# A change to a kernel

A Trainium2 kernel in raw Bass. Each change is traced through the code before it is run; then its result is given, and at the end why.

## The inputs

From the reference program:

~~~python
kernel_name = 'mk_decoder_preln_d1_seqx_r4_7ee32b'
~~~

The reference program's inputs, by name, type and shape:

~~~text
x: float32 [8, 512, 256]
ctx_1024: float32 [8, 512, 256]
L0_attn_Wq: float32 [16, 256, 16]
L0_attn_bq: float32 [16, 16]
L0_attn_Wk: float32 [16, 256, 16]
L0_attn_bk: float32 [16, 16]
L0_attn_Wv: float32 [16, 256, 16]
L0_attn_bv: float32 [16, 16]
L0_attn_Wo: float32 [256, 256]
L0_attn_bo: float32 [256]
L0_xattn_Wq: float32 [256, 256]
L0_xattn_bq: float32 [256]
L0_xattn_Wk: float32 [256, 256]
L0_xattn_bk: float32 [256]
L0_xattn_Wv: float32 [256, 256]
L0_xattn_bv: float32 [256]
L0_ffn_ln1_scale: float32 [256]
L0_ffn_ln1_shift: float32 [256]
L0_ffn_wq: float32 [256, 256]
L0_ffn_wk: float32 [256, 256]
L0_ffn_wv: float32 [256, 256]
L0_ffn_wo: float32 [256, 256]
L0_ffn_bo: float32 [256]
L0_ffn_ln2_scale: float32 [256]
L0_ffn_ln2_shift: float32 [256]
L0_ffn_gate_w: float32 [256, 8]
L0_ffn_w1: float32 [8, 256, 512]
L0_ffn_w2: float32 [8, 256, 512]
L0_ffn_w3: float32 [8, 512, 256]
~~~

## The kernel

This version passes the check below. Parts that the changes do not touch are left out, as marked.

~~~python
import math
from collections import Counter
from contextlib import ExitStack
import concourse.bass as bass
from concourse import mybir
ALU = mybir.AluOpType
ACT = mybir.ActivationFunctionType
AX_X = mybir.AxisListType.X
F32 = mybir.dt.float32
F32R = mybir.dt.float32r
BF16 = mybir.dt.bfloat16
I32 = mybir.dt.int32
U32 = mybir.dt.uint32
P = 128
NSEQ = 8
SEQ = 512
D = 256
KC = D // P
# ... lines 19 to 58 left out
PRO, FIRST, MID, LAST, DRAIN, TAIL = -1, 0, 1, NSEQ - 1, NSEQ, NSEQ + 1
def kind_of(c):
    return {-1: PRO, 0: FIRST, NSEQ - 1: LAST, NSEQ: DRAIN, NSEQ + 1: TAIL}.get(c, MID)
# ... lines 62 to 64 left out
def runs(kind, off):
    at = {PRO: -1, FIRST: 0, MID: 2, LAST: NSEQ - 1, DRAIN: NSEQ, TAIL: NSEQ + 1}[kind] + off
# ... lines 67 to 93 left out
ATT_HOOKS = {
# ... lines 95 to 105 left out
    (2, 1): [("mx1", 0, None), ("q0", 1, 0)],
# ... lines 107 to 162 left out
PARTS = ("q0", "k0", "q1", "k1")
# ... lines 164 to 166 left out
AHEAD_IN = 8 * 16
def attention_phase(nc, mem, rest, consts, x_sb, k_rows, values, name, w, x_dram=None, y_sb=None, out_dram=None, route=None, loads_ahead=()):
    first = x_dram is not None
# ... lines 170 to 174 left out
    with ExitStack() as ctx:
# ... lines 176 to 180 left out
        def sem(n):
            sems.append(nc.alloc_semaphore(name=f"{name}_{n}"))
            return sems[-1]
        def pair(n, shape):
            return [early(f"{n}_{part}", shape, F32R) for part in ("hi", "lo")]
        w_parts = [pair(n, [P, KC, D]) for n in ("wq", "wk", "wv")]
# ... lines 187 to 189 left out
        if not first:
            ln_scale, ln_shift = route["ln1_scale"], route["ln1_shift"]
# ... lines 192 to 197 left out
        hn = early("hn", [P, TT, D])
        assert mem.at == mem.start + HN_OFFSET + TT * D * 4
        ctx_tok = early("ctx_tok", [P, TT, D])
        probs = [early(f"probs{i}", [P, PT_OFF[TT]]) for i in range(2)]
        rest_both = sb("rest32", [P, 2, SEQ])
        rest32 = [rest_both[:, i, :] for i in range(2)]
        maxes = [sb(f"maxes{i}", [P, HG, TT]) for i in range(2)]
        max_parts = sb("max_parts", [P, P], BF16)
        max_rows = sb("max_rows", [2 * HG * TT, P], BF16)
        ctx_raw = sb("ctx_raw", [P, SEQ])
        bv_wide = ctx_raw[:, 0:KC * P].rearrange("p (c n) -> p c n", c=KC)
        sums = sb("sums", [P, TT, HG])
        if first:
            w_loaded = [probs[0][:, n * KC * D:(n + 1) * KC * D].rearrange("p (c n) -> p c n", c=KC) for n in range(3)]
        else:
            w_loaded, ahead_in = route["w_loaded"], route["ahead_in"]
        ctx_t = hn[:].rearrange("p t d -> p (t d)").rearrange("p (c n) -> p c n", c=KC)
        row_ps = [ctx.enter_context(nc.psum_tensor(f"{name}_row{i}", [P, SEQ], F32)) for i in range(ROW_BANKS)]
# ... lines 216 to 222 stand in the diff
        norm_done = ln_steps if first else sem("norm_done")
        part_high, mid_done, low_done = sem("part_high"), sem("mid_done"), sem("low_done")
        parts_out = [[sem(f"parts_out{i}{half}") for half in range(2)] for i in range(2)]
        rows_in = [sem(f"rows_in{g}") for g in range(NG)]
        row_scores, row_max = sem("row_scores"), sem("row_max")
        max_steps, max_out = sem("max_steps"), [sem(f"max_out{i}") for i in range(2)]
        max_in = [sem(f"max_in{g}") for g in range(NG)]
# ... lines 230 to 236 stand in the diff
        w_high, ht_high = sem("w_high"), sem("ht_high")
        bias_copied = None if first else sem("bias_copied")
        fold_steps = sem("fold_steps")
        QK_FOLDED, QK_BIAS, V_FOLDED, BIAS_DONE, FOLD_FULL = (0, 1, 0, 1, 2) if first else (1, 2, 3, 4, 5)
        stream_done, stream_out = (None, None) if first else (sem("stream_done"), sem("stream_out"))
        if not first:
            gate, ln2_scale, ln2_shift, next_row, row_of, one_hot, chosen = (
                route[n] for n in ("gate", "ln2_scale", "ln2_shift", "next_row", "row_of", "one_hot", "chosen"))
            logits, top, top_at, diff, ratio, expert_of, both, pair_w, base, picked, row_f = (
                route[n] for n in ("logits", "top", "top_at", "diff", "ratio", "expert_of", "both", "pair_w", "base", "picked", "row_f"))
            iota_e, iota_i, before_bf, ones_bf, ones, pad_at = (route[n] for n in ("iota_e", "iota_i", "before_bf", "ones_bf", "ones", "pad_at"))
            rstats, rmv, rvar, rroot, rneg = (route[n] for n in ("stats", "mv", "var", "root", "neg"))
            pad_row = ctx_raw[:, 0:ROW]
            made, set_up, route_steps, root_done, rows_normed, ratio_done = (
                sem(n) for n in ("made", "set_up", "route_steps", "root_done", "rows_normed", "ratio_done"))
            scattered = [sem(f"scattered{i}") for i in range(2)]
            pads_made, pads_done, pads_out, table_steps = (
                sem(n) for n in ("pads_made", "pads_done", "pads_out", "table_steps"))
# ... lines 255 to 259 left out
            def reached(b, step):
                return b * len(ROUTE_STEPS) + ROUTE_STEPS.index(step) + 1
# ... lines 262 to 277 left out
                back3 = (c, 0) if g == 3 else (c - 1, g + 1)
                pv = back3 if runs(kind, 0 if g == 3 else -1) else None
                yield g, row, key, pv
        def hooks(c, kind, g, step):
            for job, off, bank in table.get((g, step), []):
                if not first and c + off == 0 and job in AHEAD:
                    continue
                if 0 <= c + off < NSEQ and (job != "stats0" or c == -1):
                    turn = turns.before(c, job) if bank is not None else None
                    yield job, c + off, bank, turn
        def late_hooks(c, kind, g, at, lag, flush=True):
            if lag <= at < NU:
                yield from hooks(c, kind, g, at - lag)
            if at == (NU - 1 if flush else NU):
                for step in range(NU - lag, NU):
                    yield from hooks(c, kind, g, step)
        def tiles(c):
            return bass.ds(c * TT, TT)
# ... lines 296 to 302 stand in the diff
                def load_x(c, parity):
# ... lines 304 to 315 stand in the diff
                def store_parts(c, j, parity):
                    sp.wait_ge(low_done, c * 4 + (j + 1))
                    sp.dma_start(part_dram[parity, j].rearrange("s p t -> p s t"), parts[j][:]).then_inc(parts_out[parity][j // 2], 16)
                def load_rows(c, g, parity):
                    wait_apart(sp, parts_out[parity][g // 2], (c - parity) * 16 + 32, passed["sp"])
                    wait(sp, key_scores, ((c - 1) * NG + (g + 1)) * NU)
                    for rows, order, j0 in ((q_rows, QROWS, 0), (k_rows, KROWS, 1)):
                        src = part_dram[parity, j0 + g // 2 * 2]
                        for r, part in enumerate(order):
                            sp.dma_start(rows[g][r * DK:(r + 1) * DK, :, :],
                                         src[part, (g % 2) * 64:(g % 2) * 64 + 64, :].rearrange("(h d) t -> d h t", h=HG)
                                         ).then_inc(rows_in[g], 16)
                def load_low(e):
                    for i in range(2):
                        wait_apart(sp, scattered[i], (e + 2 - i) // 2 * 2 * TT * 16, passed["sp"])
                    sp.dma_start(route["out_w"][1][:, e].bitcast(F32).rearrange("p c n -> p (c n)"),
                                 out_split_dram[e, :, 1]).then_inc(low_in, 16)
                def body(c, kind, parity):
                    if first and kind in (PRO, FIRST):
                        for b in range(2, 4) if kind == PRO else range(4, NSEQ):
                            wait(sp, x_in[b % 2], b // 2 * 16)
                            load_x(b, b % 2)
                    for g, row, key, pv in slots(c, kind):
                        if (c, g) == (NSEQ, 1):
                            for dst, src, loaded in loads_ahead:
                                sp.dma_start(dst, src).then_inc(loaded, 16)
                        for step in range(NU):
# ... lines 343 to 360 left out
                            for job, b, bank, turn in late_hooks(c, kind, g, step, LAG_STORE, flush=False):
                                if job in PARTS:
                                    store_parts(b, PARTS.index(job), 1 - parity)
# ... lines 364 to 367 left out
                        for job, b, bank, turn in late_hooks(c, kind, g, NU, LAG_STORE, flush=False):
                            if job in PARTS:
                                store_parts(b, PARTS.index(job), 1 - parity)
# ... lines 371 to 380 left out
            def _(pe):
# ... lines 382 to 429 left out
                    if sem_ is not None:
                        mm.then_inc(sem_, 1)
                def fold_shift(which):
                    pe.wait_ge(ahead_in, AHEAD_IN)
                    for n in which:
                        for k in range(KC):
                            for kc in range(KC):
                                mm = pe.matmul(ctx_ps[:, n * KC + k:n * KC + k + 1], w_loaded[n][:, kc, k * P:(k + 1) * P],
                                               ln_shift[:, kc:kc + 1], start=(kc == 0), stop=(kc == KC - 1), skip_group_check=True)
                    mm.then_inc(fold_steps, 1)
                def body(c, kind, parity):
                    if kind == FIRST and first:
                        pe.wait_ge(ones_done, NG)
                    for g, row, key, pvg in slots(c, kind):
                        if kind == PRO and g == 2 and not first:
                            fold_shift((0, 1))
                        if kind == PRO and g == 3 and not first:
                            pe.wait_ge(fold_steps, QK_BIAS)
# ... lines 448 to 455 stand in the diff
                        for step in range(NU):
                            if row:
                                rows_unit(*row, step)
                            if key:
                                key_unit(*key, step)
                            if pvg and step in PV_AT:
                                pv(*pvg, PV_AT[step], parity if g == 3 else 1 - parity)
                            for job, b, bank, turn in hooks(c, kind, g, step):
                                if bank is None:
                                    continue
                                out, full = misc_ps[bank], misc_full[bank]
                                wait(pe, misc_free[bank], turn)
                                k = int(job[2]) if len(job) == 3 else int(job[1])
                                if job[:2] == "rt":
                                    pe.wait_ge(rows_normed, (b + 1) * 2)
                                    transposes(out, [rows_of(b)[:, t, k * P:(k + 1) * P] for t in range(TT)], full)
                                elif job == "gt0":
                                    pe.wait_ge(misc_free[1], turns.before(c, "rt1") + 1)
# ... lines 474 to 478 left out
                                elif job == "cn0":
                                    pe.wait_ge(made, 3)
                                    pe.wait_ge(route_steps, reached(b, "chosen"))
                                    flat = chosen[:].rearrange("p t e -> p (t e)")
                                    pe.matmul(out[:, 0:TT * E_N], before_bf[:], flat, start=True, stop=False, skip_group_check=True)
                                    for t in range(TT):
                                        for at in range(t + 1, TT + 1):
                                            mm = pe.matmul(out[:, at * E_N:(at + 1) * E_N], ones_bf[:], chosen[:, t, :], start=False,
                                                           stop=(t == TT - 1), skip_group_check=True)
                                    mm.then_inc(full, 1)
                                elif job[:2] == "ut":
                                    pe.wait_ge(ctx_out, b * NG + (k + 1))
                                    transposes(out, [ctx_raw[:, t * P:(t + 1) * P] for t in range(TT)], full)
                                elif job[:2] == "mt":
                                    pe.wait_ge(max_steps, (b * NG + (k + 1)) * 2)
                                    pe.transpose(out[:].bitcast(BF16)[:, 0:P], max_parts[:], ident_bf[:]).then_inc(full, 1)
                                elif job[:2] == "ht":
                                    if k == 0:
                                        wait(pe, ln_steps, (b + 1 - FROM) * LN_ALL)
# ... lines 498 to 504 stand in the diff
                                    split_product(out[:], lambda kc, i: wt[i][:, kc, k * P:(k + 1) * P], lambda kc, i: ht[i][:, kc, :], full)
                                elif job[0] == "v":
                                    for t in range(2):
                                        split_product(out[:, t * D:(t + 1) * D], lambda kc, i: ht[i][:, kc, (2 * k + t) * P:(2 * k + t + 1) * P],
                                                      lambda kc, i: w_parts[2][i][:, kc, :], full if t == 1 else None)
                                elif job[:2] == "ct":
                                    transposes(out, [ctx_tok[:, t, k * P:(k + 1) * P] for t in range(TT)], full)
                                elif job[:2] == "wo":
                                    if k == 0:
                                        pe.wait_ge(misc_free[1], turns.before(c, "ct1") + 1)
                                    for t in range(2):
                                        product(out[:, t * D:(t + 1) * D], lambda kc: ctx_t[:, kc, (2 * k + t) * P:(2 * k + t + 1) * P],
                                                lambda kc: wo[:, kc, :], full if t == 1 else None)
                each_body(pe, body, last)
            @block.scalar
            def _(act):
# ... lines 521 to 531 stand in the diff
                            ins = act.activation(w_parts[n][0][:, kc, :], w_loaded[n][:, kc, :], ACT.Copy, scale=ln_scale[:, kc:kc + 1])
                    ins.then_inc(w_high, 1)
                def exp_unit(c, g, u):
                    kt, heads = KEY_UNITS[u]
                    n = SEQ - kt * P
                    if u == 0:
                        wait(act, pv_done, c * NG + (g - 1))
                    act.wait_ge(key_scores, (c * NG + g) * NU + (u + 1))
                    at = PT_OFF[kt] + heads[0] * n
                    act.activation(probs[g % 2][:, at:at + len(heads) * n], key_ps[(u + g) % 2][:, 0:len(heads) * n],
# ... lines 542 to 547 stand in the diff
                            for job, b, bank, turn in late_hooks(c, kind, g, step, LAG_ACT):
                                if job in ("nm0", "nm1"):
                                    act.wait_ge(root_done, (b + 1) * 2)
                                    for t in (0, 1) if job == "nm0" else (2, 3):
                                        row = rows_of(b)[:, t, 0:D]
                                        ins = act.activation(row, row, ACT.Identity, scale=rroot[:, t:t + 1], bias=rneg[:, t:t + 1])
                                    ins.then_inc(rows_normed, 1)
                                elif job == "ratio":
                                    act.wait_ge(route_steps, reached(b, "diff"))
                                    act.activation(ratio[:], diff[:], ACT.Exp).then_inc(ratio_done, 1)
                                if bank is None or job[:2] in ("ut", "wo", "gt", "cn"):
                                    continue
                                k = int(job[2]) if len(job) == 3 else int(job[1])
                                act.wait_ge(misc_full[bank], turn + 1)
                                src, free = misc_ps[bank], misc_free[bank]
                                if job[:2] == "rt":
                                    act.wait_ge(low_done, min(c + 1, NSEQ) * 4)
                                    act.activation(route_ht(k)[:], src[:], ACT.Identity, scale=ln2_scale[:, k:k + 1],
                                                   bias=ln2_shift[:, k:k + 1]).then_inc(free, 1)
# ... lines 567 to 575 left out
                                else:
                                    j = PARTS.index(job)
                                    if kind == PRO and job == "q0":
# ... lines 579 to 610 left out
            def _(dve):
                dve.memset(max_parts[:], 0.0).then_inc(setup_done, 1)
                if first:
# ... lines 614 to 616 left out
                    ins.then_inc(setup_done, 1)
                dve.wait_ge(setup_done, MEMSETS)
# ... lines 619 to 635 left out
                def ln_apply(b, n, src, dst):
                    dve.wait_ge(rstd_done, b * POWS + (n + 1))
                    for t in range(TT):
                        ins = dve.tensor_scalar(dst(t), src(t), mv[:, t, 0:1], rstd[:, t:t + 1], ALU.subtract, ALU.mult)
                    ins.then_inc(norm_done, 1)
                def split(b, bank, turn, j):
                    dve.wait_ge(part_high, b * 4 + (j + 1))
                    wait(dve, low_done, b * 4 + (j - 1))
                    dve.scalar_tensor_tensor(out=rest32[j % 2][:], in0=misc_ps[bank][:], scalar=bias[:, j % 2, j // 2:j // 2 + 1],
                                             in1=parts[j][:, 0, :], op0=ALU.add, op1=ALU.subtract).then_inc(misc_free[bank], 1)
                def max_to_parts(b, g):
# ... lines 647 to 652 left out
                    dve.tensor_tensor(max_parts[:, m:2 * m], mflat, max_parts[:, 0:m], ALU.subtract).then_inc(max_steps, 1)
                def off_two(c, b):
                    return b == c - 2
                def route_job(c, b, job):
# ... lines 657 to 668 left out
                    elif job == "rs2":
# ... lines 670 to 675 left out
                        dve.tensor_scalar(rneg[:], rmv[:, :, 0], -1.0, None, ALU.mult)
# ... lines 677 to 686 left out
                    elif job == "top_at":
# ... lines 688 to 691 left out
                        dve.tensor_tensor(diff[:], top[:, :, 1], top[:, :, 0], ALU.subtract).then_inc(route_steps, 1)
# ... lines 693 to 718 left out
                    elif job == "second":
                        after("first")
                        dve.tensor_tensor(pair_w[:, :, 1], pair_w[:, :, 0], ratio[:], ALU.mult).then_inc(route_steps, 1)
                    elif job == "scaled":
                        after("second")
                        dve.tensor_tensor(picked[:], one_hot[:], pair_w[:].unsqueeze(3).to_broadcast([P, TT, 2, E_N]),
                                          ALU.mult).then_inc(route_steps, 1)
# ... lines 726 to 728 left out
                    elif job == "picked":
                        dve.wait_ge(misc_free[0], turns.before(c, "cn0") + 1)
                        for k in range(2):
                            ins = dve.tensor_tensor(picked[:, :, k, :], one_hot[:, :, k, :], base[:], ALU.mult)
# ... lines 733 to 740 left out
                def make_table():
# ... lines 742 to 759 left out
                    done(dve.scalar_tensor_tensor(out=padded[:], in0=iota_e[:], scalar=-float(REGION), in1=nrow[:], op0=ALU.mult, op1=ALU.add))
                    done(dve.tensor_scalar(padded[:], padded[:], float(P - 1), None, ALU.add))
                    done(dve.tensor_copy(padded_i[:], padded[:]))
                    shift = P.bit_length() - 1
                    done(dve.tensor_scalar(padded_i[:], padded_i[:], shift, None, ALU.logical_shift_right))
                    done(dve.tensor_copy(n_tiles[:], padded_i[:]))
                    done(dve.tensor_tensor_scan(tiles_upto[:], ones[:], n_tiles[:], 0.0, ALU.mult, ALU.add))
                    done(dve.tensor_tensor(passed_tile, iota_t.unsqueeze(2).to_broadcast([1, MT + 1, E_N]),
                                           tiles_upto[0:1, :].unsqueeze(1).to_broadcast([1, MT + 1, E_N]), ALU.is_ge))
                    done(dve.tensor_scalar(padded[:], n_tiles[:], -float(P), float(REGION), ALU.mult, ALU.add))
                    done(dve.tensor_tensor(skipped, passed_tile, padded[0:1, :].unsqueeze(1).to_broadcast([1, MT + 1, E_N]), ALU.mult))
                    done(dve.tensor_reduce(tile_f, skipped, AX_X, ALU.add))
                    done(dve.scalar_tensor_tensor(out=tile_f, in0=iota_t, scalar=float(P), in1=tile_f, op0=ALU.mult, op1=ALU.add))
                    done(dve.tensor_scalar(tile_f, tile_f, float(PAD_TILE), None, ALU.min))
                    done(dve.tensor_copy(tile_row[:], tile_f))
                    done(dve.tensor_reduce(tile_f, passed_tile, AX_X, ALU.add))
                    done(dve.tensor_scalar(tile_f, tile_f, float(E_N - 1), None, ALU.min))
                    done(dve.tensor_copy(tile_expert[:], tile_f))
                if not first:
                    dve.wait_ge(made, 1)
                    dve.tensor_copy(iota_e[:], iota_i[:]).then_inc(set_up, 1)
                    dve.wait_ge(set_up, 1)
# ... lines 782 to 801 stand in the diff
                        if kind == PRO and g == (1 if first else 3):
                            if not first:
                                dve.wait_ge(fold_steps, V_FOLDED)
                                dve.tensor_copy(bias[:, 2, :], ctx_ps[:, 2 * KC:3 * KC]).then_inc(bias_copied, 1)
                                dve.wait_ge(bias_copied, 1)
                            dve.tensor_copy(bv_wide, bias[:, 2, :].unsqueeze(2).to_broadcast([P, KC, P])).then_inc(fold_steps, 1)
                        if kind == PRO and g == 3:
                            dve.wait_ge(fold_steps, FOLD_FULL)
                            dve.wait_ge(consts_in, C_ALL)
                            dve.tensor_tensor(bo_row[:], ctx_ps[:, 0:D], bo_row[:], ALU.add).then_inc(setup_done, 1)
                        for step in range(NU):
                            if row:
                                qt, heads = ROW_UNITS[step]
                                n = (qt + 1) * P
                                dve.wait_ge(row_scores, (c * NG + g) * NU + (step + 1))
                                dve.tensor_reduce(maxes[g % 2][:, heads[0]:heads[-1] + 1, qt],
                                                  row_ps[step % ROW_BANKS][:, 0:len(heads) * n].rearrange("p (h n) -> p h n", n=n),
                                                  AX_X, ALU.max, negate=True).then_inc(row_max, 1)
                            for job, b, bank, turn in late_hooks(c, kind, g, step, LAG_SPLIT):
                                if job in PARTS:
                                    split(b, bank, turn, PARTS.index(job))
                                elif job[:2] == "ht":
                                    k = int(job[2])
                                    dve.wait_ge(ht_high, b * 2 + (k + 1))
                                    dve.tensor_tensor(ht[1][:, k, :], misc_ps[bank][:], ht[0][:, k, :], ALU.subtract).then_inc(misc_free[bank], 1)
                            for job, b, bank, turn in hooks(c, kind, g, step):
# ... lines 828 to 844 left out
                                elif job == "norm1" and kind == PRO:
                                    ln_apply(b, 0, xt, lambda t: hn[:, t, :])
                                elif job[:2] == "ut":
# ... lines 848 to 852 left out
                                    dve.tensor_tensor(
                                        ctx_tok[:, :, k * HG * DK:(k + 1) * HG * DK].rearrange("p t (h n) -> p t h n", h=HG),
                                        src[:, :, :, 0:DK], sums[:].unsqueeze(3).to_broadcast([P, TT, HG, DK]),
                                        ALU.mult).then_inc(misc_free[bank], 1)
# ... lines 857 to 873 left out
            def _(pool):
# ... lines 875 to 887 left out
                def make_places():
                    pool.wait_ge(setup_done, MEMSETS + 3)
                    pool.wait_ge(fold_steps, V_FOLDED)
                    pool.iota(y_sb[:, :, PLACE].bitcast(I32), pattern=[[P, NT]], base=0, channel_multiplier=1).then_inc(made, 1)
                def route_job(c, b, job):
                    if job == "root":
# ... lines 894 to 896 left out
                        pool.tensor_tensor(rneg[:], rneg[:], rroot[:], ALU.mult).then_inc(root_done, 1)
# ... lines 898 to 911 left out
                def body(c, kind, parity):
                    for g, row, key, pvg in slots(c, kind):
                        if kind == PRO and g == 3 and not first:
# ... lines 915 to 917 left out
                        for step in range(NU):
# ... lines 919 to 926 left out
                            for job, b, bank, turn in hooks(c, kind, g, step):
                                if not first and b == c - 2:
                                    route_job(c, b, job)
                                elif job == "norm1":
                                    pool.wait_ge(ln_steps, (b - FROM) * LN_ALL + 3)
                                    pool.tensor_tensor(rstd[:], var_eps[:], minus_half[:].to_broadcast([P, TT]), ALU.pow).then_inc(rstd_done, 1)
                                    if kind != PRO:
                                        pool.tensor_tensor(hn[:], x_sb[:, tiles(b), :], mv[:, :, 0:1].to_broadcast([P, TT, D]),
                                                           ALU.subtract).then_inc(less_mean, 1)
                                elif job == "norm2" and kind != PRO:
                                    pool.wait_ge(rstd_done, (b - FROM) * POWS + 1)
                                    pool.wait_ge(less_mean, b)
                                    dst = hn[:] if first else y_sb[:, tiles(b), 0:D]
                                    pool.tensor_tensor(dst, hn[:], rstd[:].unsqueeze(2).to_broadcast([P, TT, D]), ALU.mult).then_inc(norm_done, 1)
                                elif job == "norm3" and not first:
                                    pool.wait_ge(rstd_done, (b - FROM) * POWS + 1)
                                    pool.tensor_tensor(var2[:], mv[:, :, 1], rstd[:], ALU.mult).then_inc(rstd_done, 1)
                                    pool.wait_ge(rstd_done, (b - FROM) * POWS + 2)
                                    pool.tensor_tensor(var2[:], var2[:], rstd[:], ALU.mult).then_inc(rstd_done, 1)
# ... lines 946 to 951 left out
                                    pool.tensor_tensor(hn[:], y_sb[:, tiles(b), 0:D], rstd2[:].unsqueeze(2).to_broadcast([P, TT, D]),
                                                       ALU.mult).then_inc(ln_steps, 1)
                                elif job == "bias":
                                    pool.wait_ge(setup_done, MEMSETS + 3 + 1)
# ... lines 956 to 959 left out
                            for job, b, bank, turn in late_hooks(c, kind, g, step, LAG_SPLIT):
                                if job in PARTS:
                                    j = PARTS.index(job)
# ... lines 963 to 965 left out
                                    pool.tensor_tensor(parts[j][:, 2, :], rest32[j % 2][:], parts[j][:, 1, :], ALU.subtract).then_inc(low_done, 1)
# ... lines 967 to 972 left out
    passed = {e: ctx.enter_context(nc.semaphore(f"passed_{e}")) for e in ("sp", "dve", "pool", "act")}
# ... lines 974 to 989 left out
CROSS_HOOKS = {
# ... lines 991 to 998 left out
    (3, 0): [("q0", 1, 1)],
# ... lines 1000 to 1010 left out
def cross_phase(nc, mem, rest, consts, x_sb, y_sb, w, ctx_dram, past_sems, w_hidden, w_out, split_dram, out_split_dram, route, w_next):
    ident, minus_half = consts["ident"], consts["minus_half"]
    with ExitStack() as ctx:
# ... lines 1014 to 1018 left out
        def psum(n, count):
            return [ctx.enter_context(nc.psum_tensor(f"cross_{n}{i}", [P, SEQ], F32)) for i in range(count)]
        def sem(n):
            return ctx.enter_context(nc.semaphore(f"cross_{n}"))
# ... lines 1023 to 1025 left out
        route["w_loaded"] = w_rows
        w_turned = [pair(f"{n}_turned", [P, KC, D]) for n in ("wq", "wk", "wv")]
# ... lines 1028 to 1045 left out
        bias_in, w_full, w_high, w_ready = sem("bias_in"), sem("w_full"), sem("w_high"), sem("w_ready")
# ... lines 1047 to 1054 left out
        BIAS_ALL = 3 * 16
        WHOLE, HALVES = 4, 3
# ... lines 1057 to 1087 left out
        with nc.Block() as block:
            @block.sync
            def _(sp):
                for src, dst in ((w["bq"], bq), (w["bk"], bk)):
                    sp.dma_start(dst[:], src.rearrange("(c p) -> p c", p=P),
                                 allow_slow_non_contiguous=True).then_inc(bias_in, 16)
                sp.dma_start(bv_row[:], w["bv"].rearrange("(o n) -> o n", o=1).to_broadcast([P, D])).then_inc(bias_in, 16)
                def load_whole(n):
                    wait(sp, whole_low, n - WHOLE + 1)
                    src = chunk_at(n)[0]
                    dst = whole[n % WHOLE]
                    if len(src.shape) == 3:
                        dst = dst.rearrange("p (c d) -> p c d", c=2)
                    sp.dma_start(dst, src).then_inc(whole_in[n % WHOLE], 16)
                def store_halves(n):
                    sp.wait_ge(whole_low, n + 1)
                    for k, dst in enumerate(chunk_at(n)[1]):
                        sp.dma_start(dst, halves[n % HALVES][k].bitcast(F32)).then_inc(halves_out[n % HALVES], 16)
                def load_ahead():
                    sp.wait_ge(w_full, 3)
                    for src, dst in zip((w_next["wq"], w_next["wk"], w_next["wv"]), w_rows):
                        sp.dma_start(dst, src.rearrange("(c p) n -> p c n", p=P)).then_inc(route["ahead_in"], 16)
                    for n in ("ln1_scale", "ln1_shift", "ln2_scale", "ln2_shift"):
                        sp.dma_start(route[n][:], w_next[n].rearrange("(c p) -> p c", p=P),
                                     allow_slow_non_contiguous=True).then_inc(route["ahead_in"], 16)
                    sp.dma_start(route["gate"][:], w_next["gate_w"].rearrange("(c p) n -> p c n", p=P)).then_inc(route["ahead_in"], 16)
# ... lines 1114 to 1129 left out
            def _(pe):
# ... lines 1131 to 1145 left out
                def body(c, kind, parity):
                    for qt, score, turn_, out_ in slots(c, kind):
                        for step in range(CROSS_STEPS):
                            if step == 0 and score:
                                n = c * TT + qt
                                if qt == 0:
                                    for need in ("q0", "q1", "k0", "k1"):
# ... lines 1153 to 1204 left out
            def _(act):
                for n, src in enumerate((misc_ps[0], misc_ps[1], score_ps[0])):
                    act.wait_ge(w_full, n + 1)
                    act.activation(w_turned[n][0][:].rearrange("p c n -> p (c n)"), src[:], ACT.Copy).then_inc(w_high, 1)
                act.wait_ge(bias_in, BIAS_ALL)
                def body(c, kind, parity):
                    for qt, score, turn_, out_ in slots(c, kind):
                        for step in range(CROSS_STEPS):
# ... lines 1213 to 1221 left out
                            for job, b, bank, turn in hooks(c, kind, qt, step):
# ... lines 1223 to 1232 left out
                                else:
                                    dst, bias = (q_t, bq) if job[0] == "q" else (k_t, bk)
                                    act.activation(dst[1 - parity][0][:, k, :], src[:], ACT.Identity, bias=bias[:, k:k + 1]).then_inc(high, 1)
# ... lines 1236 to 1241 left out
            def _(dve):
                def low(out, src, high):
                    return dve.tensor_tensor(out, src, high, ALU.subtract)
                for n, src in enumerate((misc_ps[0], misc_ps[1], score_ps[0])):
                    dve.wait_ge(w_high, n + 1)
                    hi, lo = (part[:].rearrange("p c n -> p (c n)") for part in w_turned[n])
                    low(lo, src[:], hi).then_inc(w_ready, 1)
                def body(c, kind, parity):
                    for qt, score, turn_, out_ in slots(c, kind):
                        for step in range(CROSS_STEPS):
                            if step == 0 and score:
# ... lines 1253 to 1256 left out
                                dve.tensor_scalar(minus_max[:, qt % 2:qt % 2 + 1], row_max[:, qt % 2:qt % 2 + 1], -1.0, None, ALU.mult).then_inc(minus_done, 1)
# ... lines 1258 to 1262 left out
                            if step == 2 and out_:
# ... lines 1264 to 1271 left out
                                dve.scalar_tensor_tensor(out=xs, in0=out_ps[:, 0:D], scalar=inv_sums[:, oq:oq + 1], in1=xs,
                                                         op0=ALU.mult, op1=ALU.add).then_inc(out_free, 1)
                            for job, b, bank, turn in hooks(c, kind, qt, step):
# ... lines 1275 to 1285 left out
                                elif job == "norm":
                                    dve.wait_ge(rstd_done, b + 1)
                                    for t in range(TT):
                                        ins = dve.tensor_scalar(hn[:, t, :], xt(t), mv[:, t, 0:1], rstd[:, t:t + 1], ALU.subtract, ALU.mult)
                                    ins.then_inc(ln_steps, 1)
                                else:
# ... lines 1292 to 1300 left out
                                    else:
                                        dst, bias = (q_t, bq) if job[0] == "q" else (k_t, bk)
                                        hi, lo = (part[:, k, :] for part in dst[1 - parity])
                                        ins = dve.scalar_tensor_tensor(out=lo, in0=src[:], scalar=bias[:, k:k + 1], in1=hi, op0=ALU.add,
                                                                       op1=ALU.subtract)
                                    ins.then_inc(misc_free[bank], 1)
                        if (c, qt) in NEXT_STATS:
                            next_stats(NEXT_STATS.index((c, qt)))
                        if (c, qt) == NEXT_MEAN:
                            next_mean()
                        if (c, qt) in NEXT_NORM:
                            next_norm(NEXT_NORM.index((c, qt)))
# ... lines 1313 to 1323 left out
                def next_norm(t):
                    if t == 0:
                        dve.wait_ge(ahead_powers, 1)
                    dve.tensor_scalar(y_sb[:, t, 0:D], x_sb[:, t, :], next_mv[:, t, 0:1], next_root[:, t:t + 1],
                                      ALU.subtract, ALU.mult).then_inc(ahead_steps, 1)
                each_body(dve, body)
            @block.gpsimd
            def _(pool):
                nc.clear_and_free_semaphores(past_sems)
                pool.wait_ge(bias_in, BIAS_ALL)
                def body(c, kind, parity):
# ... lines 1335 to 1338 left out
                    for qt in range(TT):
# ... lines 1340 to 1343 left out
                        if runs(kind, 0):
                            for n in chunks_of(c * TT + qt):
                                pool.wait_ge(whole_high, n + 1)
                                pool.tensor_tensor(halves[n % HALVES][1], whole[n % WHOLE], halves[n % HALVES][0], ALU.subtract).then_inc(whole_low, 1)
# ... lines 1348 to 1351 left out
                def next_powers():
# ... lines 1353 to 1355 left out
                    pool.tensor_tensor(var2[:], next_mv[:, :, 1], next_root[:], ALU.mult).then_inc(ahead_powers, 1)
                    pool.wait_ge(ahead_powers, 2)
                    pool.tensor_tensor(var2[:], var2[:], next_root[:], ALU.mult).then_inc(ahead_powers, 1)
# ... lines 1359 to 1362 left out
                def next_rows():
# ... lines 1364 to 1366 left out
                    pool.tensor_tensor(next_hn[:], y_sb[:, 0:TT, 0:D], rstd2[:].unsqueeze(2).to_broadcast([P, TT, D]), ALU.mult)
                each_body(pool, body)
def make_route(nc, ctx, mem):
# ... lines 1370 to 1373 left out
    return dict(
# ... lines 1375 to 1387 left out
        ahead_in=ctx.enter_context(nc.semaphore("ahead_in")), cross_w_in=ctx.enter_context(nc.semaphore("cross_w_in")),
        cross_ctx_in=[ctx.enter_context(nc.semaphore(f"cross_ctx_in{i}")) for i in range(2)])
def expert_phase(nc, mem, consts, y_sb, route, sorted_dram, out_rows):
    ident = consts["ident"]
    hidden_w = route["hidden"]
    tile_expert, tile_row, ln_scale, ln_shift = (route[n] for n in ("tile_expert", "tile_row", "ln2_scale", "ln2_shift"))
    mem = mem.again()
    with ExitStack() as ctx:
        def sb(n, shape, dt=F32):
            return [mem.take(f"expert_{n}{i}", shape, dt) for i in range(2)]
        def psum(n, count):
            return [ctx.enter_context(nc.psum_tensor(f"expert_{n}{i}", [P, HID], F32)) for i in range(count)]
        def sem(n):
            return ctx.enter_context(nc.semaphore(f"expert_{n}"))
# ... lines 1402 to 1431 left out
        with nc.Block() as block:
# ... lines 1433 to 1502 left out
            def _(act):
                def step(j, k, m):
# ... lines 1505 to 1508 left out
                    if turn is not None:
                        act.wait_ge(turned, turn + 1)
                        for kc in range(KC):
                            ins = act.activation(turned_rows[:, kc, :], turn_ps[0][:, kc * P:(kc + 1) * P], ACT.Identity,
                                                 scale=ln_scale[:, kc:kc + 1], bias=ln_shift[:, kc:kc + 1])
# ... lines 1514 to 1521 left out
            def _(dve):
                def step(j, k, m):
                    turn, hid, out = parts(j)
                    if out is not None:
                        dve.wait_ge(ht_high, out + 1)
                        dve.tensor_tensor(hidden_t[1][:].rearrange("p c n -> p (c n)"), ht_ps[0][:],
                                          hidden_t[0][:].rearrange("p c n -> p (c n)"), ALU.subtract).then_inc(ht_done, 1)
                    if turn is not None:
                        dve.wait_ge(rows_high, turn + 1)
                        dve.tensor_tensor(rows_t[1][k][:], turned_rows, rows_t[0][k][:], ALU.subtract).then_inc(rows_low, 1)
                    if hid is not None:
# ... lines 1533 to 1535 left out
                        dve.tensor_tensor(hidden[:], b_ps[h][:], hidden[:], ALU.mult).then_inc(hidden_done, 1)
                    if out is not None:
# ... lines 1538 to 1541 left out
                        dve.tensor_scalar(result[k][:], out_ps[k][:, 0:D], meta[m][:, bass.ds(e + 1, 1)], None, ALU.mult).then_inc(result_done, 1)
                each_tile(dve, -2, step)
def decoder_layer(nc, a, out_dram):
    with ExitStack() as ctx:
# ... lines 1546 to 1558 left out
        split_dram = nc.dram_tensor("split_weights", (E_N, P, 2, 2, KC, HID), F32).ap()
        out_split_dram = nc.dram_tensor("split_out_weights", (E_N, P, 2, HC * D), F32).ap()
# ... lines 1561 to 1566 left out
        loads_ahead = [(dst, a["L0_xattn_" + n].rearrange("(c p) n -> p c n", p=P), route["cross_w_in"])
                       for n, dst in zip(("Wq", "Wk", "Wv"), cross_w_rows)]
        loads_ahead += [(dst, a["ctx_1024"][i].rearrange("(t p) d -> p t d", p=P), route["cross_ctx_in"][i])
                        for i, dst in enumerate(cross_ctx_rows)]
        past_sems = attention_phase(nc, early, rest, consts, x_sb, k_rows, values, "self", {n: a["L0_attn_" + m] for n, m in dict(
            wq="Wq", wk="Wk", wv="Wv", wo="Wo", bq="bq", bk="bk", bv="bv", bo="bo").items()}, x_dram=a["x"], loads_ahead=loads_ahead)
        cross_phase(nc, early, rest, consts, x_sb, y_sb, {n: a["L0_xattn_" + m] for n, m in dict(
            wq="Wq", wk="Wk", wv="Wv", bq="bq", bk="bk", bv="bv").items()}, a["ctx_1024"], past_sems, (a["L0_ffn_w1"], a["L0_ffn_w2"]), a["L0_ffn_w3"], split_dram, out_split_dram, route,
            {n: a["L0_ffn_" + n] for n in ("wq", "wk", "wv", "ln1_scale", "ln1_shift", "ln2_scale", "ln2_shift", "gate_w")})
# ... lines 1576 to 1578 left out
_INS = ["x", "ctx_1024"] + ["L0_attn_" + n for n in ("Wq", "bq", "Wk", "bk", "Wv", "bv", "Wo", "bo")] + [
    "L0_xattn_" + n for n in ("Wq", "bq", "Wk", "bk", "Wv", "bv")] + [
    "L0_ffn_" + n for n in ("ln1_scale", "ln1_shift", "wq", "wk", "wv", "wo", "bo", "ln2_scale", "ln2_shift", "gate_w", "w1", "w2", "w3")]
# ... lines 1582 to 1596 left out
~~~

## The check

Each version is built for the chip and then run in the instruction-level simulator with its race detector on. The run must end, and the outputs must be finite and agree with the reference within bounds. A version can fail by a data race, a semaphore race, a deadlock, NaN or inf, wrong values, a read of memory that it has not written, or a refusal by the build. The simulator fills memory that was never written with NaN and refuses most reads of bytes that still belong to an earlier tile. The race detector takes semaphore waits and drains, with what follows from them, as order. Queue order serves between TensorE's matmuls and transposes, except in the row-tile case below; on another engine it does not order a compute instruction's write after an earlier compute instruction's read, whatever the distance. It also counts as data races, when nothing orders them, two engines on one PSUM bank and 32-partition quadrant, reads included; two matmuls from different row tiles of one tiling mode into one bank and quadrant; and two Pool instructions in which different Q7 cores both read or both write the same 16 partitions, the cores being counted from each operand's start partition. A wait on an engine's compute instruction covers its earlier compute instructions. Most reads of SBUF or PSUM bytes last written under another tensor's name are refused, padding included.

## Change 1, to the kernel above

~~~diff
--- before.py
+++ after.py
@@ -216,7 +216,7 @@
         key_ps = [ctx.enter_context(nc.psum_tensor(f"{name}_key{i}", [P, SEQ], F32)) for i in range(2)]
         ctx_ps = ctx.enter_context(nc.psum_tensor(f"{name}_ctx", [P, SEQ], F32))
         misc_ps = [ctx.enter_context(nc.psum_tensor(f"{name}_misc{i}", [P, SEQ], F32)) for i in range(2)]
-        weights_in, consts_in = sem("weights_in"), sem("consts_in")
+        weights_in, bias_in, consts_in = [sem(f"{n}_in") for n in ("wq", "wk", "wv")] if first else None, sem("bias_in"), sem("consts_in")
         x_in = [sem(f"x_in{i}") for i in range(2)] if first else None
         setup_done, ones_done = sem("setup_done"), sem("ones_done")
         ln_steps, rstd_done, resid_done, less_mean = sem("ln_steps"), sem("rstd_done"), sem("resid_done"), sem("less_mean")
@@ -230,7 +230,7 @@
         key_scores, exp_done, mask_done = sem("key_scores"), sem("exp_done"), sem("mask_done")
         pv_done, ctx_out, sums_done = sem("pv_done"), sem("ctx_out"), sem("sums_done")
         LN_ALL, POWS, FROM = (4, 1, 0) if first else (4, 5, 1)
-        W_ALL, C_ALL = (16 * 6, 16 * 5) if first else (0, 16 * 2)
+        W_ALL, BIAS_ALL, C_ALL = 16 * KC, 16 * 3, 16 * 2
         MEMSETS = 2 if first else 1
         passed = consts["passed"]
         misc_full, misc_free = [sem(f"misc_full{i}") for i in range(2)], [sem(f"misc_free{i}") for i in range(2)]
@@ -296,7 +296,7 @@
         def load_head_weights(eng, n):
             for kc in range(KC):
                 eng.dma_start(w_loaded[n][:, kc, :].rearrange("p (h k) -> p h k", h=H),
-                              w[("wq", "wk", "wv")[n]][:, kc * P:(kc + 1) * P, :].rearrange("h p k -> p h k")).then_inc(weights_in, 16)
+                              w[("wq", "wk", "wv")[n]][:, kc * P:(kc + 1) * P, :].rearrange("h p k -> p h k")).then_inc(weights_in[n], 16)
         with nc.Block() as block:
             @block.sync
             def _(sp):
@@ -304,12 +304,12 @@
                     sp.dma_start(x_sb[:, tiles(c), :],
                                  x_dram[bass.ds(c, 1), :, :].rearrange("o (t p) d -> p (o t) d", p=P)).then_inc(x_in[parity], 16)
                 def load_column(dst, src):
-                    sp.dma_start(dst, src, allow_slow_non_contiguous=True).then_inc(consts_in, 16)
+                    sp.dma_start(dst, src, allow_slow_non_contiguous=True).then_inc(bias_in, 16)
                 if first:
                     load_x(0, 0)
-                    load_head_weights(sp, 2)
                     for n, src in enumerate((w["bq"], w["bk"], w["bv"])):
                         load_column(bias[:, n, :], src.rearrange("(c g) k -> (g k) c", c=KC))
+                    load_head_weights(sp, 2)
                     load_x(1, 1)
                 sp.dma_start(wo[:], w["wo"].rearrange("(c p) n -> p c n", p=P)).then_inc(consts_in, 16)
                 sp.dma_start(bo_row[:], w["bo"].rearrange("(o n) -> o n", o=1).to_broadcast([P, D])).then_inc(consts_in, 16)
@@ -448,8 +448,7 @@
                             fold_shift((2,))
                         if kind == PRO and g == 3:
                             pe.wait_ge(fold_steps, BIAS_DONE)
-                            if not first:
-                                pe.wait_ge(consts_in, C_ALL)
+                            pe.wait_ge(consts_in, C_ALL)
                             product(ctx_ps[:, 0:D], lambda kc: bv_wide[:, kc, :], lambda kc: wo[:, kc, :], fold_steps)
                         if kind == FIRST and g == 3:
                             pe.wait_ge(setup_done, MEMSETS + 3 + 1)
@@ -498,7 +497,7 @@
                                     transposes(out, [hn[:, t, k * P:(k + 1) * P] for t in range(TT)], full)
                                 elif job[0] in "qk":
                                     if kind == PRO and job == "q0":
-                                        pe.wait_ge(setup_done, MEMSETS + 3)
+                                        pe.wait_ge(setup_done, MEMSETS + "qkv".index(job[0]) + 1)
                                     if job == "q0":
                                         pe.wait_ge(misc_free[1], turns.before(c, "ht1") + 1)
                                     wt = w_parts["qk".index(job[0])]
@@ -521,11 +520,11 @@
                 if first:
                     load_head_weights(act, 0)
                     load_head_weights(act, 1)
-                    act.wait_ge(weights_in, W_ALL)
                 else:
                     act.wait_ge(ahead_in, AHEAD_IN)
-                for n in range(3):
+                def high_weights(n):
                     if first:
+                        act.wait_ge(weights_in[n], W_ALL)
                         ins = act.activation(w_parts[n][0][:], w_loaded[n], ACT.Copy)
                     else:
                         for kc in range(KC):
@@ -542,6 +541,8 @@
                                    ACT.Exp, scale=DK ** -0.5).then_inc(exp_done, 1)
                 def body(c, kind, parity):
                     for g, row, key, pvg in slots(c, kind):
+                        if kind == PRO and g >= 1:
+                            high_weights(g - 1)
                         for step in range(NU):
                             if key:
                                 exp_unit(*key, step)
@@ -782,20 +783,20 @@
                     dve.tensor_scalar(next_row[0][:], iota_e[:], float(REGION), None, ALU.mult).then_inc(set_up, 1)
                 def body(c, kind, parity):
                     for g, row, key, pvg in slots(c, kind):
-                        if kind == PRO and g == 1:
+                        if kind == PRO and g >= 1:
+                            n = g - 1
+                            if not first and n == 0:
+                                dve.wait_ge(ahead_in, AHEAD_IN)
+                            dve.wait_ge(w_high, n + 1)
                             if first:
-                                dve.wait_ge(consts_in, C_ALL)
+                                ins = dve.tensor_tensor(w_parts[n][1][:], w_loaded[n], w_parts[n][0][:], ALU.subtract)
                             else:
-                                dve.wait_ge(ahead_in, AHEAD_IN)
-                            for n in range(3):
-                                dve.wait_ge(w_high, n + 1)
-                                if first:
-                                    ins = dve.tensor_tensor(w_parts[n][1][:], w_loaded[n], w_parts[n][0][:], ALU.subtract)
-                                else:
-                                    for kc in range(KC):
-                                        ins = dve.scalar_tensor_tensor(out=w_parts[n][1][:, kc, :], in0=w_loaded[n][:, kc, :], scalar=ln_scale[:, kc:kc + 1],
-                                                                       in1=w_parts[n][0][:, kc, :], op0=ALU.mult, op1=ALU.subtract)
-                                ins.then_inc(setup_done, 1)
+                                for kc in range(KC):
+                                    ins = dve.scalar_tensor_tensor(out=w_parts[n][1][:, kc, :], in0=w_loaded[n][:, kc, :], scalar=ln_scale[:, kc:kc + 1],
+                                                                   in1=w_parts[n][0][:, kc, :], op0=ALU.mult, op1=ALU.subtract)
+                            ins.then_inc(setup_done, 1)
+                            if first and n == 0:
+                                dve.wait_ge(bias_in, BIAS_ALL)
                         if kind == PRO and g == 2 and not first:
                             dve.wait_ge(fold_steps, QK_FOLDED)
                             dve.tensor_copy(bias[:, 0:2, :].rearrange("p n k -> p (n k)"), ctx_ps[:, 0:2 * KC]).then_inc(fold_steps, 1)
~~~

### Trace

1. Hunks in order.
- 216: `weights_in` becomes three semaphores when first, `bias_in` is new, `consts_in` stays.
- 230: `W_ALL=32`, `BIAS_ALL=48`, `C_ALL=32`.
- 296: weight DMAs increment `weights_in[n]`.
- 304: bias columns increment `bias_in`, and the wv load moves after them.
- 448: PE at PRO g 3 always waits on `consts_in`.
- 498: the q0 wait drops from `MEMSETS + 3` to `MEMSETS + "qkv".index(job[0]) + 1`.
- 521 and 541: ACT's high parts move from the prologue into PRO slots g 1, 2, 3.
- 782: DVE's low parts move likewise, one matrix per slot, and DVE waits on `bias_in` at g 1.

2. Do the DMA counts agree? KC = 256/128 = 2. `load_head_weights` issues 2 DMAs per n, so each `weights_in[n]` ends at 32 = `W_ALL`. There are three `load_column` calls, so `bias_in` ends at 48. The printed `wo` and `bo_row` DMAs give `consts_in` 32. The Trainium skill's DMA page says that only the full increment shows that the data landed. All three waits ask for the full total of their own group, so partial increments from different DMAs cannot meet them.

3. First phase, `bias` and `bv_wide`. DVE waits `bias_in >= 48` at g 1 and then makes `bv_wide`, which increments `fold_steps` to 1 = BIAS_DONE. PE at g 3 waits for this and for `consts_in >= 32`, so `wo` has landed before `product(ctx_ps[:, 0:D], ...)`. DVE's `bo_row` add waits FOLD_FULL = 2 and C_ALL. These reads are ordered. ACT's own wait before using `bias` in q0 stands in the left-out lines after `if kind == PRO and job == "q0":`, so it stays unsettled.

4. ACT to DVE per matrix. ACT runs `high_weights(0)` at g 1, `(1)` at g 2 and `(2)` at g 3, so `w_high` reaches 1, 2, 3. DVE at g 1, 2, 3 waits `w_high >= 1`, `2`, `3` and increments `setup_done` to MEMSETS+1, +2, +3. The pairs match. The middle trip g 2 is the wk matrix on both engines.

5. Deadlock? DVE at g 2 needs ACT's g 2 head. ACT's g 1 late jobs need PE's ht results and DVE's norm at an earlier or equal slot. PE's q0 at (2,1) asks for `setup_done` MEMSETS+1, made at DVE's g 1. For not-first, PE's g 2 `fold_shift((0, 1))` waits only `ahead_in`, DVE's g 2 QK_FOLDED then follows, and PE's g 3 QK_BIAS=2 is made by DVE at g 2. DVE's g 3 V_FOLDED=3 comes from PE's g 3 `fold_shift((2,))`, issued before PE waits BIAS_DONE=4. No cycle shows in the printed lines.

6. `w_loaded` in the first phase is a view of `probs[0]`. ACT's `exp_unit` overwrites it only after FIRST-time `key_scores`. DVE reads wv at PRO g 3. Those scores depend on PE, q/k parts and stored rows. The row loads are part of that chain, through slots whose positions are partly left out. Nothing printed shows an exp ahead of it.

7. The readers of `w_parts`. The q/k branch reads `wt = w_parts["qk".index(job[0])]`, both hi and lo. The new wait sits under `if kind == PRO and job == "q0":`. There job[0] is always "q", the index is 0, and the value is always MEMSETS+1. Before the change this one wait covered all three matrices for everything PE issued afterwards. Now it covers only wq. What orders k0 against the wk parts, which ACT and DVE write at their g 2 heads (`setup_done` MEMSETS+2)?

8. The remaining wait in front of k0 is `wait(pe, misc_free[bank], turn)`. q0 runs at (2,1) with bank 0, and PARTS lists the order q0, k0, q1, k1. If k0 takes bank 0, its wait is on q0's DVE `split`. That instruction is issued after DVE's g 2 head, so wk low would be covered and its `w_high` wait would bring in the high part. If k0 takes bank 1, the previous PRO user is ht1: q0 itself waits `misc_free[1]` at `turns.before(c, "ht1") + 1`. That release is the DVE subtraction into `ht[1]`, found through `late_hooks`, which flushes inside its own slot. With ht1 in g 1, it precedes the g 2 head and covers neither wk part. The table line for k0 is left out. Alternating banks, with q0 on 0, points to bank 1.

9. On that reading, PE finishes q0 and goes to k0 with no wait that follows ACT's `high_weights(1)` or DVE's subtraction into `w_parts[1][1]`. The engines run independent streams, so SBUF `w_parts[1]` has a write and a read that nothing orders. q0's own matmuls only delay PE and give no order.

10. The v jobs read `w_parts[2]`, written at g 3. In the not-first phase PE's g 3 wait for BIAS_DONE=4 comes from a DVE copy after wv low, so it covers them. In the first phase BIAS_DONE=1 was made at g 1 and covers nothing of g 3. The v jobs rest on `misc_free` from a `split`, whose place is left out. That is a second weak point of the same kind.

11. Not-first k0: PE's QK_BIAS wait stands at g 3, too late for a k0 in g 2. It has the same exposure as the first phase.

12. Weighing: the counts, DMA groups and slot order hold. The index expression is meant to vary by matrix but is fixed at 0 by its guard, leaving wk (and in the first phase wv) without a direct wait. Only bank turns might cover them. The likelier bank order does not, so a data race on the wk parts is forecast. A read of unwritten bytes is the second form of the same fault. A pass remains possible if the unseen table puts k0 behind a g 2 release.

Verdict before the run: it fails with a data race (chance of passing: 29 in 100).

### Result

The version failed with a data race.

~~~text
RaceCondition: Single-core race (core 0)
READ(self_wk_hi_136) without proper synchronization with prior op WRITE(self_wk_hi_136) which is Activation instruction #8, but this READ is only synchronized with Activation instructions through #7.
Prior Instruction I-4683 : ACT Activation wait:S[self_wk_in]>=32 out=[dt.float32r@self_wk_hi_136_set:[[512, 128], [1, 512]]] in=[dt.float32@self_probs0_159_set+512:[[5120, 128], [1, 512]], 0, 1, 0] func=ActivationFunctionType.Copy  update:S[self_w_high]++1
Current Instruction I-890 :  PE Matmult wait:S[self_misc_free1]>=1 out=[dt.float32@self_misc1_set:[[512, 128], [1, 512]]] in=[dt.float32r@self_ht_hi_147_set:[[1024, 128], [1, 512]], dt.float32r@self_wk_hi_136_set:[[512, 128], [1, 128]]] start_tensor_calc=True stop_tensor_calc=False tile_size=(128, 128) tile_position=(0, 0) 
~~~

## Trying a fix

Steps 7 to 9 found this: Matmult I-890, held only by `misc_free1` >= 1, reads `self_wk_hi_136` written by Activation #8 (I-4683). k0 needs `setup_done` MEMSETS + 2 before its matmuls. The `v` branch, step 10, needs MEMSETS + 3 directly.

~~~diff
--- before.py
+++ after.py
@@ -497,5 +497,5 @@
                                     transposes(out, [hn[:, t, k * P:(k + 1) * P] for t in range(TT)], full)
                                 elif job[0] in "qk":
-                                    if kind == PRO and job == "q0":
+                                    if kind == PRO and job in ("q0", "k0"):
                                         pe.wait_ge(setup_done, MEMSETS + "qkv".index(job[0]) + 1)
                                     if job == "q0":
@@ -504,4 +504,6 @@
                                     split_product(out[:], lambda kc, i: wt[i][:, kc, k * P:(k + 1) * P], lambda kc, i: ht[i][:, kc, :], full)
                                 elif job[0] == "v":
+                                    if kind in (PRO, FIRST) and job == "v0":
+                                        pe.wait_ge(setup_done, MEMSETS + "qkv".index(job[0]) + 1)
                                     for t in range(2):
                                         split_product(out[:, t * D:(t + 1) * D], lambda kc, i: ht[i][:, kc, (2 * k + t) * P:(2 * k + t + 1) * P],
~~~

DVE's wk subtraction waits for `w_high` >= 2, so its MEMSETS + 2 covers both wk parts; MEMSETS + 3 does so for wv. The k0 wait needs only the g 2 heads of ACT and DVE. A `v0` placed in g 2 would deadlock, though its place after the q and k jobs is likelier. ACT's left-out bias wait at q0 is the other risk, likely on `fold_steps`. Chance of passing: 83 in 100.

The patched version passed the check.

The run confirms the k0 wait, though the patched version was not run on a chip. It cures the reported race and keeps the per-slot weight preparation; PE gives up only starting k0 before wk is ready and v0 before wv is ready. The `v0` wait was not tested alone and is not proven needed. The forecast guessed at left-out lines for v0's slot and ACT's bias wait; the pass excludes the feared deadlock.

## Why change 1 failed

The rule comes from the message: a read must be synchronized with the instruction that wrote the bytes. Before the change, one PE wait for all three low parts, each made after its high part, stood in front of every later q, k and v matmul.

A chip would be exposed too: engines run their own streams and synchronize only through semaphores, and PE could load stale or half-written weights. Not run on a chip.

The trace in hindsight. Steps 7 to 9 decided it and hold: the index fixed at 0, then k0 with no wait that follows ACT's g 2 write. Step 8 rested on left-out table lines for k0's bank and ht1's place; the message settles the bank. Step 10's doubt about wv is not reported by the message; the patched version adds a v0 wait at `MEMSETS + 3`, but whether the race there was real in the failing version was not run. Step 11's second-phase k0 is covered by the same guard, its race likewise not run. The pass settles for the check the doubts left in steps 3 and 6 on ACT's `bias` wait and the `probs[0]` reuse.

To carry over. When one wait that covered several buffers is narrowed as their writes move later, check that each later reader stands behind a wait that covers its buffer, and evaluate any per-job expression under the guard that encloses it.
